# A change to a kernel

A Trainium2 kernel in raw Bass. Each change is traced through the code before it is run; then its result is given, and at the end why.

## The inputs

From the reference program:

~~~python
kernel_name = 'mk_adj_ffn_d1_adj_r2_af7ca8'
~~~

The reference program's inputs, by name, type and shape:

~~~text
x: float32 [16, 512, 128]
adj: int32 [16, 512, 512]
L0_gnn_W: float32 [128, 128]
L0_gnn_a: float32 [1, 256]
L0_ffn_Wr: float32 [128, 8]
L0_ffn_br: float32 [8]
L0_ffn_W1: float32 [8, 128, 256]
L0_ffn_b1: float32 [8, 256]
L0_ffn_W2: float32 [8, 256, 128]
L0_ffn_b2: float32 [8, 128]
L0_ffn_gamma: float32 [128]
L0_ffn_beta: float32 [128]
~~~

## The kernel

This version passes the check below. Parts that the changes do not touch are left out, as marked.

~~~python
from contextlib import ExitStack
import concourse.bass as bass
from concourse import mybir
F32 = mybir.dt.float32
F32R = mybir.dt.float32r
BF16 = mybir.dt.bfloat16
I32 = mybir.dt.int32
U32 = mybir.dt.uint32
ALU = mybir.AluOpType
ACT = mybir.ActivationFunctionType
AX_X = mybir.AxisListType.X
P = 128
MASKED = float(2**53)
ALPHA = 0.2
LN_EPS = 1e-5
CAPACITY_FACTOR = 1.25
TOP_K = 2
def batch_at(half, n):
    h = half + n // 2
    return 2 * h + n % 2, h, n % 2
def gat_moe_kernel(nc, x, adj, gnn_w, gnn_a, w_router, b_router, w1, b1, w2, b2, gamma, beta, out):
    B, N, D = x.shape
    E, _, F = w1.shape
    T = N // P
    FC = F // P
    KC = TOP_K * FC
    WHX = D + 3
    BANK = 512
# ... lines 29 to 33 left out
    with ExitStack() as ctx:
        def sb(name, shape, dt=F32):
            return ctx.enter_context(nc.sbuf_tensor(name, shape, dt))
        def psum(name, shape, dt=F32):
            return ctx.enter_context(nc.psum_tensor(name, shape, dt))
        def sem(name):
            return ctx.enter_context(nc.semaphore(name))
        x_all = sb("x_all", [P, B, T * D])
        x1_all = sb("x1_all", [P, B, T * D])
# ... lines 43 to 45 left out
        ones = sb("ones", [P, P])
# ... lines 47 to 58 left out
        whx = [sb(f"whx{i}", [P, T, WHX]) for i in range(3)]
        masked_even = sb("masked_even", [P, T, N])
        leaky = sb("leaky", [P, T, N])
        logit = sb("logit", [P, T, N])
        prob_t = sb("prob_t", [P, T, N])
        dst_max = sb("dst_max", [P, T])
        z_max = sb("z_max", [P, T])
        row_max = sb("row_max", [P, T])
        shift_pos = sb("shift_pos", [P, T])
        shift_neg = sb("shift_neg", [P, T])
        inv_sum = sb("inv_sum", [P, T])
        bn12 = [sb(f"bn12_{i}", [P, 2, T, 3]) for i in range(2)]
# ... lines 71 to 109 left out
        b2_spread = nc.dram_tensor("b2_spread", [B, D], F32, kind="Internal")
# ... lines 111 to 113 left out
        with ExitStack() as attention:
            def early(name, shape, dt=F32):
                return attention.enter_context(nc.sbuf_tensor(name, shape, dt))
# ... lines 117 to 135 left out
        av_ps = banks[:, 6:8, :].rearrange("p b (u n) -> p (b u) n", u=2)
# ... lines 137 to 149 left out
        s_dconst = sem("vector_constants")
# ... lines 151 to 164 left out
        s_shift = sem("row_shift_chain")
        s_leaky = sem("leaky_ready")
        s_logit = sem("logit_ready")
# ... lines 168 to 172 left out
        s_hexp = sem("h_exp_ready")
        s_x1p = sem("x1_part_ready")
        s_x1 = sem("x1_ready")
# ... lines 176 to 229 left out
        def in_range(half, n, last=B - 1):
            return not isinstance(half, int) or 0 <= 2 * half + n <= last
# ... lines 232 to 234 left out
        END = B - 2
        NORM_LAG = 5
        PAIRS = T // 2
        WARM = (0, 4, 4, 8)
        B2_FIRST = 4
        def past(half, b, k):
            return not isinstance(half, int) or b >= k
        def waits_met(engine):
            engine.sem_inc(s_met[engine.engine], 1)
# ... lines 244 to 246 left out
            def load_x(b):
                if b >= 4:
                    sp.wait_ge(s_x[b % 4], 16 * (b // 4))
                sp.dma_start(x_all[:, b, :].rearrange("p (t d) -> p t d", t=T), x_dram[b]).then_inc(s_x[b % 4], 16)
            def load_small():
                sp.dma_start(beta_less_one[:], beta.rearrange("(a d) -> a d", a=1).to_broadcast([P, D])).then_inc(s_gb, 16)
                sp.dma_start(gamma_bc[:], gamma.rearrange("(a d) -> a d", a=1).to_broadcast([P, D])).then_inc(s_gb, 16)
                sp.dma_start(wr_sb[:], w_router).then_inc(s_rw, 16)
                sp.dma_start(br_sb[:], b_router.rearrange("(a e) -> a e", a=1).to_broadcast([B, E])).then_inc(s_rw, 16)
                sp.dma_start(b1_sb[:], b1).then_inc(s_rw, 16)
                sp.dma_start(b2_sb[:], b2).then_inc(s_rw, 16)
# ... lines 258 to 269 left out
            def load_w1(b):
                par = b % 2
                if b >= 2:
                    sp.wait_ge(s_hid_ps, KC * (b - 1))
                for k in range(TOP_K):
                    e = sp.value_load(top_idx[b:b + 1, k:k + 1], min_val=0, max_val=E - 1)
                    sp.dma_start(w1_pair[par][:, k].bitcast(F32), w1_parts[:, e].bitcast(F32)).then_inc(s_w1[par], 16)
            def load_w2(b):
                par = b % 2
                if b >= 2:
                    sp.wait_ge(s_w2, TOP_K * (b - 1))
                for k in range(TOP_K):
                    e = sp.value_load(top_idx[b:b + 1, k:k + 1], min_val=0, max_val=E - 1)
                    sp.dma_start(w2r[par][:, k, :, :], w2[e].rearrange("(c p) d -> p c d", p=P)).then_inc(s_w2r[par], 16)
# ... lines 284 to 308 left out
        def _(pool):
# ... lines 310 to 317 left out
            def load_adj(b):
                if b >= 2:
                    pool.wait_ge(s_mask, b - 1)
                nc.gpsimd.dma_start(adj_sb[b % 2][:], adj_dram[b]).then_inc(s_adj[b % 2], 16)
            def norms(b):
                first, second = b < B, 0 <= b - NORM_LAG <= END
                kinds = slice(0 if first else 1, 2 if second else 1)
                bn, rstd = bn12[b % 2], rstd12[b % 4]
                if b >= 1:
                    pool.wait_ge(s_norm, 2 * b)
                if first:
                    if b >= 4:
                        pool.wait_ge(s_wh, T * (b - 3))
                    pool.wait_ge(s_bn1, PAIRS * b + PAIRS)
                if second:
                    c = b - NORM_LAG
                    if c >= 1:
                        pool.wait_ge(s_n2, 2 * c)
                    if c >= 2:
                        pool.wait_ge(s_x2, T * (c - 1))
                    pool.wait_ge(s_bn2, PAIRS * c + PAIRS)
                nc.gpsimd.tensor_scalar(var12[:, kinds, :], bn[:, kinds, :, 2], 1.0 / D, LN_EPS, ALU.mult,
                                        ALU.add).then_inc(s_norm, 1)
                if second:
                    nc.gpsimd.tensor_scalar(nm2[:], bn[:, 1, :, 1], -1.0, 0.0, ALU.mult, ALU.add).then_inc(s_n2, 1)
                pool.wait_ge(s_norm, 2 * b + 1)
                nc.gpsimd.tensor_tensor(rstd[:, kinds, :], var12[:, kinds, :],
                                        minus_half[:].unsqueeze(1).to_broadcast([P, 2, T])[:, kinds, :],
                                        ALU.pow).then_inc(s_norm, 1)
                if second:
                    pool.wait_ge(s_norm, 2 * b + 2)
                    pool.wait_ge(s_n2, 2 * c + 1)
                    nc.gpsimd.tensor_tensor(nb2[b % 2][:], nm2[:], rstd[:, 1, :], ALU.mult).then_inc(s_n2, 1)
            def scale_x2(b):
                c = b + NORM_LAG
                pool.wait_ge(s_x1, b + 1)
                pool.wait_ge(s_xt_ps, b + 1)
                pool.wait_ge(s_n2, 2 * b + 2)
                for t in range(T):
                    tile = slice(t * D, (t + 1) * D)
                    nc.gpsimd.tensor_scalar(x_all[:, b, tile], x1_all[:, b, tile], rstd12[c % 4][:, 1, t:t + 1],
                                            nb2[c % 2][:, t:t + 1], ALU.mult, ALU.add).then_inc(s_x2, 1)
            def split_w1_lo(part):
                es = slice(part * E // 4, (part + 1) * E // 4)
                pool.wait_ge(s_w1hi, part + 1)
                nc.gpsimd.tensor_tensor(w1_parts[:, es, 1, :], w1_parts[:, es, 1, :].bitcast(F32),
                                        w1_parts[:, es, 0, :].bitcast(F32), ALU.subtract).then_inc(s_w1lo, 1)
            def norm2_last_tile(t):
                pool.wait_ge(s_mv2, t + 1)
                nc.gpsimd.tensor_scalar(veps2[:, t:t + 1], mv2[:, t, 1:2], LN_EPS, 1.0, ALU.add, ALU.mult).then_inc(s_n2e, 1)
                pool.wait_ge(s_n2e, 1 + 2 * t)
                nc.gpsimd.tensor_tensor(rstd2[:, t:t + 1], veps2[:, t:t + 1], minus_half[:, t:t + 1],
                                        ALU.pow).then_inc(s_n2e, 1)
            def step(n):
                if 0 <= n + 3 <= END + NORM_LAG:
                    norms(n + 3)
                if 0 <= n - 2 <= END:
                    scale_x2(n - 2)
                if 0 <= n + 4 <= B - 1:
                    load_adj(n + 4)
            load_adj(0)
            load_adj(1)
            norms(0)
            norms(1)
            load_adj(2)
            norms(2)
            load_adj(3)
            for n in range(B + 1):
                step(n)
                if 5 <= n < 9:
                    split_w1_lo(n - 5)
            for t in range(T):
                norm2_last_tile(t)
            pool.wait_ge(s_gb, 32)
            nc.gpsimd.tensor_scalar(beta_less_one[:], beta_less_one[:], -1.0, 1.0, ALU.add, ALU.mult).then_inc(s_const, 1)
            pool.wait_ge(s_const, 4)
            pool.wait_ge(s_idx, 1)
            e = pool.value_load(top_idx[0:1, 1:2], min_val=0, max_val=E - 1)
            pool.wait_ge(s_w1lo, 4)
            nc.gpsimd.tensor_copy(w1_pair[0][:, 1], w1_parts[:, e]).then_inc(s_pick[1], 1)
            pool.wait_ge(s_b2_row, 1)
            nc.gpsimd.dma_start(b2_spread[:, :], b2_rows[:]).then_inc(s_b2_out, 16)
            pool.wait_ge(s_b2_out, 16)
            for i, part in enumerate((slice(0, B2_FIRST), slice(B2_FIRST, B))):
                nc.gpsimd.dma_start(b2_mix[:, part, :], b2_spread[part, :].rearrange("(a b) d -> a b d", a=1).to_broadcast(
                    [P, part.stop - part.start, D])).then_inc(s_b2mix[i], 16)
            def norm3(half, n):
# ... lines 405 to 411 left out
                waits_met(pool)
                nc.gpsimd.tensor_scalar(veps3[:], mv3[par][:, :, 1], LN_EPS, 1.0, ALU.add, ALU.mult).then_inc(s_pch3, 1)
                nc.gpsimd.tensor_scalar(nm3[:], mv3[par][:, :, 0], -1.0, 0.0, ALU.mult, ALU.add).then_inc(s_pch3, 1)
                pool.wait_ge(s_pch3, base + 2)
                nc.gpsimd.tensor_tensor(rstd3[par][:], veps3[:], minus_half[:], ALU.pow).then_inc(s_pch3, 1)
                pool.wait_ge(s_pch3, base + 3)
                nc.gpsimd.tensor_tensor(nb3[par][:], nm3[:], rstd3[par][:], ALU.mult).then_inc(s_pch3, 1)
            def step2(half, n):
                if in_range(half, n):
                    norm3(half, n)
# ... lines 422 to 433 left out
        def _(dve):
            nc.vector.memset(ones[:], 1.0).then_inc(s_dconst, 1)
            for i in range(3):
                nc.vector.memset(whx[i][:], 1.0).then_inc(s_dconst, 1)
            dve.wait_ge(s_gw, 48)
            nc.vector.bn_stats(w_stats[:], gnn_w_sb[:]).then_inc(s_centre, 1)
            dve.wait_ge(s_centre, 1)
            nc.vector.bn_aggr(w_mean[:], w_stats[:]).then_inc(s_centre, 1)
            dve.wait_ge(s_centre, 2)
            nc.vector.tensor_scalar(gnn_w_centred[:], gnn_w_sb[:], w_mean[:, 0:1], None, ALU.subtract).then_inc(s_centre, 1)
            def stats1(b):
                dve.wait_ge(s_x[b % 4], 16 * (b // 4) + 16)
                if b >= 2:
                    dve.wait_ge(s_norm, 2 * (b - 1))
                for t in range(0, T, 2):
                    nc.vector.bn_stats(bn12[b % 2][:, 0, t:t + 2, :].rearrange("p t k -> p (t k)"),
                                       x_all[:, b, t * D:(t + 2) * D].rearrange("p (t d) -> p d t", t=2)).then_inc(s_bn1, 1)
            def make_mask(b):
                dve.wait_ge(s_adj[b % 2], 16 * (b // 2) + 16)
                nc.vector.tensor_scalar(mask[:], adj_sb[b % 2][:], 0.0, -MASKED, ALU.is_le, ALU.mult).then_inc(s_mask, 1)
            def masked_max(b, t):
                if t == 0:
                    dve.wait_ge(s_mask, b + 1)
                    dve.wait_ge(s_dst, b + 1)
                nc.vector.tensor_tensor_reduce(out=masked_dst[b % 2][:, t, :], in0=mask[:, t, :], in1=dst_ps, scale=1.0,
                                               scalar=-3e38, op0=ALU.add, op1=ALU.max,
                                               accum_out=dst_max[:, t:t + 1]).then_inc(s_md, 1)
            def shift_max(b):
                dve.wait_ge(s_md, T * b + T)
                nc.vector.tensor_tensor(z_max[:], whx[b % 3][:, :, 1], dst_max[:], ALU.add).then_inc(s_shift, 1)
            def shift_row(b):
                dve.wait_ge(s_shift, 4 * b + 1)
                nc.vector.scalar_tensor_tensor(out=row_max[:], in0=z_max[:], scalar=ALPHA, in1=z_max[:], op0=ALU.mult,
                                               op1=ALU.max).then_inc(s_shift, 1)
            def shift_low(b):
                dve.wait_ge(s_shift, 4 * b + 2)
                if b >= 1:
                    dve.wait_ge(s_leaky, T * b)
                nc.vector.scalar_tensor_tensor(out=shift_neg[:], in0=whx[b % 3][:, :, 1], scalar=ALPHA, in1=row_max[:],
                                               op0=ALU.mult, op1=ALU.subtract).then_inc(s_shift, 1)
            def shift_high(b):
                dve.wait_ge(s_shift, 4 * b + 2)
                nc.vector.tensor_tensor(shift_pos[:], whx[b % 3][:, :, 1], row_max[:], ALU.subtract).then_inc(s_shift, 1)
            def logits(b, t):
                if t == 0:
                    dve.wait_ge(s_shift, 4 * b + 4)
                dve.wait_ge(s_leaky, T * b + t + 1)
                if b >= 1:
                    dve.wait_ge(s_lt, T * (b - 1) + t + 1)
                nc.vector.scalar_tensor_tensor(out=logit[:, t, :], in0=masked_dst[b % 2][:, t, :],
                                               scalar=shift_pos[:, t:t + 1], in1=leaky[:, t, :],
                                               op0=ALU.add, op1=ALU.max).then_inc(s_logit, 1)
            def invert_sums(b):
                if b >= 1:
                    dve.wait_ge(s_hatt, T * b)
                dve.wait_ge(s_av, T * b + T)
                nc.vector.reciprocal(inv_sum[:], av_ps[:, :, D]).then_inc(s_inv, 1)
            def residual_pos(b):
                dve.wait_ge(s_hatt, T * b + T)
                nc.vector.scalar_tensor_tensor(out=x1_part[:], in0=h_att[:].rearrange("p t d -> p (t d)"), scalar=0.0,
                                               in1=x_all[:, b, :], op0=ALU.max, op1=ALU.add).then_inc(s_x1p, 1)
            def residual_neg(b):
                dve.wait_ge(s_hexp, b + 1)
                dve.wait_ge(s_x1p, b + 1)
                nc.vector.scalar_tensor_tensor(out=x1_all[:, b, :], in0=h_exp[:], scalar=1.0, in1=x1_part[:],
                                               op0=ALU.min, op1=ALU.add).then_inc(s_x1, 1)
            def stats2(b):
                dve.wait_ge(s_x1, b + 1)
                if b >= 2:
                    dve.wait_ge(s_n2, 2 * (b - 1))
                for t in range(0, T, 2):
                    nc.vector.bn_stats(bn12[(b + NORM_LAG) % 2][:, 1, t:t + 2, :].rearrange("p t k -> p (t k)"),
                                       x1_all[:, b, t * D:(t + 2) * D].rearrange("p (t d) -> p d t", t=2)).then_inc(s_bn2, 1)
            def scale_x2_last(t):
                tile = slice(t * D, (t + 1) * D)
                dve.wait_ge(s_n2e, 2 + 2 * t)
                nc.vector.tensor_scalar(x_all[:, B - 1, tile], x1_all[:, B - 1, tile], mv2[:, t, 0:1], rstd2[:, t:t + 1],
                                        ALU.subtract, ALU.mult).then_inc(s_x2e, 1)
            def step(n):
                if 0 <= n - 2 <= END:
                    residual_neg(n - 2)
                if 0 <= n + 4 <= B - 1:
                    stats1(n + 4)
                if 0 <= n <= B - 1:
                    shift_low(n)
                if 0 <= n - 2 <= END:
                    stats2(n - 2)
                if 0 <= n <= B - 1:
                    shift_high(n)
                if 0 <= n + 1 <= B - 1:
                    masked_max(n + 1, 0)
                if 0 <= n <= B - 1:
                    logits(n, 0)
                if 0 <= n <= B - 1:
                    logits(n, 1)
                if 0 <= n - 1 <= END:
                    invert_sums(n - 1)
                if 0 <= n + 1 <= B - 1:
                    masked_max(n + 1, 1)
                if 0 <= n <= B - 1:
                    logits(n, 2)
                if 0 <= n + 1 <= B - 1:
                    masked_max(n + 1, 2)
                if 0 <= n <= B - 1:
                    logits(n, 3)
                if 0 <= n + 1 <= B - 1:
                    masked_max(n + 1, 3)
                if 0 <= n - 1 <= END:
                    residual_pos(n - 1)
                if 0 <= n + 1 <= B - 1:
                    shift_max(n + 1)
                if 0 <= n + 2 <= B - 1:
                    make_mask(n + 2)
                if 0 <= n + 1 <= B - 1:
                    shift_row(n + 1)
            stats1(0)
            stats1(1)
            make_mask(0)
            stats1(2)
            for t in range(T):
                masked_max(0, t)
            shift_max(0)
            make_mask(1)
            shift_row(0)
            stats1(3)
            for n in range(B + 1):
                step(n)
            def split_x2t_lo(half, n):
                b, h, par = batch_at(half, n)
                if past(half, b, 2):
                    dve.wait_ge(s_hid_ps, KC * (b - 1))
                dve.wait_ge(s_hi, b + 1)
                nc.vector.tensor_tensor(x2t_lo[par][:], x2t_all[:, b, :], x2t_hi[par][:].bitcast(F32),
                                        ALU.subtract).then_inc(s_x2lo, 1)
            def invert_tile(t):
                b = B - 1
                if t == 0:
                    dve.wait_ge(s_hatt, T * b)
                dve.wait_ge(s_av, T * b + t + 1)
                nc.vector.reciprocal(inv_sum[:, t:t + 1], last_av_ps[t][:, D:D + 1]).then_inc(s_inv, 1)
            def residual_pos_tile(t):
                b, tile = B - 1, slice(t * D, (t + 1) * D)
                dve.wait_ge(s_hatt, T * b + t + 1)
                nc.vector.scalar_tensor_tensor(out=x1_part[:, tile], in0=h_att[:, t, :], scalar=0.0,
                                               in1=x_all[:, b, tile], op0=ALU.max, op1=ALU.add).then_inc(s_x1p, 1)
            def residual_neg_tile(t):
                b, tile = B - 1, slice(t * D, (t + 1) * D)
                dve.wait_ge(s_hexp, b + t + 1)
                dve.wait_ge(s_x1p, b + t + 1)
                nc.vector.scalar_tensor_tensor(out=x1_all[:, b, tile], in0=h_exp[:, tile], scalar=1.0,
                                               in1=x1_part[:, tile], op0=ALU.min, op1=ALU.add).then_inc(s_x1, 1)
            def stats_tile(t):
                b, tile = B - 1, slice(t * D, (t + 1) * D)
                dve.wait_ge(s_x1, b + t + 1)
                nc.vector.bn_stats(bn2[:, t, :], x1_all[:, b, tile]).then_inc(s_bn2e, 1)
            def aggregate_tile(t):
                dve.wait_ge(s_bn2e, t + 1)
                nc.vector.bn_aggr(mv2[:, t, :], bn2[:, t, :]).then_inc(s_mv2, 1)
# ... lines 592 to 614 left out
            def link(ins):
                rc[0] += 1
                ins.then_inc(s_rdve, 1)
                dve.wait_ge(s_rdve, rc[0])
            def row_softmax(src, dst, s, n_act):
                link(nc.vector.reduce_max(s[:, 0:1], src, AX_X))
                link(nc.vector.tensor_scalar(s[:, 1:2], s[:, 0:1], -1.0, None, ALU.mult))
                dve.wait_ge(s_ract, n_act)
                link(nc.vector.reciprocal(s[:, 3:4], s[:, 2:3]))
                link(nc.vector.tensor_scalar(dst, r_exp[:], s[:, 3:4], None, ALU.mult))
# ... lines 625 to 679 left out
            def add_b2(half, n):
                b, h, par = batch_at(half, n)
                if isinstance(half, int) and b == B2_FIRST:
                    dve.wait_ge(s_b2mix[1], 16)
                nc.vector.tensor_tensor(x_all[:, b, :].rearrange("p (t d) -> p t d", t=T),
                                        x_all[:, b, :].rearrange("p (t d) -> p t d", t=T),
                                        b2_mix[:, b, :].unsqueeze(1).to_broadcast([P, T, D]), ALU.add).then_inc(s_x2b, 1)
            def add_beta(half, n):
                b, h, par = batch_at(half, n)
                nc.vector.tensor_tensor(x1_all[:, b, :].rearrange("p (t d) -> p t d", t=T),
                                        x1_all[:, b, :].rearrange("p (t d) -> p t d", t=T),
                                        beta_less_one[:].unsqueeze(1).to_broadcast([P, T, D]), ALU.add).then_inc(s_x1b, 1)
            def sum_z(half, n):
                b, h, par = batch_at(half, n)
                dve.wait_ge(s_y, b + 1)
                dve.wait_ge(s_x2b, b + 1)
                if past(half, b, 2):
                    dve.wait_ge(s_zn, T * (b - 1))
                waits_met(dve)
                nc.vector.tensor_tensor(zs[par], y_ps[par], x_all[:, b, :], ALU.add).then_inc(s_z, 1)
            def stats3(half, n):
                b, h, par = batch_at(half, n)
                dve.wait_ge(s_z, b + 1)
                if past(half, b, 1):
                    dve.wait_ge(s_mv3, T * b)
                waits_met(dve)
                for t in range(T):
                    nc.vector.bn_stats(bn3[:, t, :], zs[par][:, t * D:(t + 1) * D]).then_inc(s_bn3, 1)
            def aggregate3(half, n):
                b, h, par = batch_at(half, n)
                dve.wait_ge(s_bn3, T * b + T)
                if past(half, b, 2):
                    dve.wait_ge(s_pch3, 4 * (b - 1))
                waits_met(dve)
                for t in range(T):
                    nc.vector.bn_aggr(mv3[par][:, t, :], bn3[:, t, :]).then_inc(s_mv3, 1)
            def scale_gamma(half, n):
                b, h, par = batch_at(half, n)
                dve.wait_ge(s_zn, T * b + T)
                if past(half, b, 1):
                    dve.wait_ge(s_o, b)
                waits_met(dve)
                nc.vector.tensor_tensor(zg.rearrange("p (t d) -> p t d", t=T), zn[par].rearrange("p (t d) -> p t d", t=T),
                                        gamma_bc[:].unsqueeze(1).to_broadcast([P, T, D]), ALU.mult).then_inc(s_zg, 1)
            def finish(half, n):
                b, h, par = batch_at(half, n)
                if past(half, b, 2):
                    dve.wait_ge(s_store[par], 16 * h)
                dve.wait_ge(s_zg, b + 1)
                dve.wait_ge(s_x1b, b + 1)
                waits_met(dve)
                nc.vector.tensor_tensor(out_sb[par], zg, x1_all[:, b, :], ALU.add).then_inc(s_o, 1)
# ... lines 732 to 759 left out
            def gamma_tile(t):
                par, tile = 1, slice(t * D, (t + 1) * D)
                nc.vector.scalar_tensor_tensor(out=zn[par][:, tile], in0=last_y_ps[t], scalar=mv3[par][:, t, 0:1],
                                               in1=gamma_bc[:], op0=ALU.subtract, op1=ALU.mult).then_inc(s_zg_last, 1)
            def out_tile(t):
                b, par, tile = B - 1, 1, slice(t * D, (t + 1) * D)
                dve.wait_ge(s_zg_last, t + 1)
                dve.wait_ge(s_pow_last, 2 * t + 2)
                if t == 0:
                    dve.wait_ge(s_store[par], 16 * (b // 2))
                    dve.wait_ge(s_x1b, b + 1)
                nc.vector.scalar_tensor_tensor(out=out_sb[par][:, tile], in0=zn[par][:, tile],
                                               scalar=rstd3[par][:, t:t + 1], in1=x1_all[:, b, tile], op0=ALU.mult,
                                               op1=ALU.add).then_inc(s_o_last, 1)
            def last_stats(t):
                b, par = B - 1, (B - 1) % 2
                if t == 0:
                    dve.wait_ge(s_mv3, T * (B - 1))
                    dve.wait_ge(s_pch3, 4 * (b - 1))
                dve.wait_ge(s_y_last, t + 1)
                nc.vector.bn_stats(bn3[:, t, :], last_y_ps[t]).then_inc(s_bn3_last, 1)
                dve.wait_ge(s_bn3_last, t + 1)
                nc.vector.bn_aggr(mv3[par][:, t, :], bn3[:, t, :]).then_inc(s_mv3_last, 1)
# ... lines 783 to 806 left out
        def _(act):
            def copy_xnt(b):
                act.wait_ge(s_xt_ps, b + 1)
                if b >= 1:
                    act.wait_ge(s_wh_ps, b)
                nc.scalar.copy(xnt[:], tr_ps).then_inc(s_xt, 1)
            def copy_wh(b):
                act.wait_ge(s_wh_ps, b + 1)
                if b < 3:
                    act.wait_ge(s_dconst, 4)
                else:
                    act.wait_ge(s_av, T * (b - 2))
                    act.wait_ge(s_shift, 4 * (b - 2))
                act.wait_ge(s_norm, 2 * b + 2)
                for t in range(T):
                    nc.scalar.activation(whx[b % 3][:, t, 0:D + 2], wh_ps[:, t, 0:D + 2], ACT.Copy,
                                         scale=rstd12[b % 4][:, 0, t:t + 1]).then_inc(s_wh, 1)
            def leaky_part(b, t):
                if t == 0:
                    act.wait_ge(s_shift, 4 * b + 3)
                if b >= 1:
                    act.wait_ge(s_logit, T * (b - 1) + t + 1)
                nc.scalar.activation(leaky[:, t, :], masked_dst[b % 2][:, t, :], ACT.Identity,
                                     bias=shift_neg[:, t:t + 1], scale=ALPHA).then_inc(s_leaky, 1)
            def normalize(b):
                act.wait_ge(s_inv, b + 1)
                if b >= 1:
                    act.wait_ge(s_hexp, b)
                    act.wait_ge(s_x1p, b)
                for t in range(T):
                    nc.scalar.activation(h_att[:, t, :], av_ps[:, t, 0:D], ACT.Copy,
                                         scale=inv_sum[:, t:t + 1]).then_inc(s_hatt, 1)
            def exp_h(b):
                act.wait_ge(s_hatt, T * b + T)
                if b >= 1:
                    act.wait_ge(s_x1, b)
                nc.scalar.activation(h_exp[:], h_att[:].rearrange("p t d -> p (t d)"), ACT.Exp).then_inc(s_hexp, 1)
            def last_normalize(t):
                b = B - 1
                if t == 0:
                    act.wait_ge(s_hexp, b)
                    act.wait_ge(s_x1p, b)
                    act.wait_ge(s_x1, b)
                act.wait_ge(s_inv, b + t + 1)
                nc.scalar.activation(h_att[:, t, :], last_av_ps[t][:, 0:D], ACT.Copy,
                                     scale=inv_sum[:, t:t + 1]).then_inc(s_hatt, 1)
                act.wait_ge(s_hatt, T * b + t + 1)
                nc.scalar.activation(h_exp[:, t * D:(t + 1) * D], h_att[:, t, :], ACT.Exp).then_inc(s_hexp, 1)
            def probs(b, t):
                act.wait_ge(s_lt, T * b + t + 1)
                if b >= 1:
                    act.wait_ge(s_av, T * (b - 1) + t + 1)
                nc.scalar.activation(prob_t[:, t, :], lt_ps[t % 2], ACT.Exp).then_inc(s_prob, 1)
            def copy_x2t(b):
                act.wait_ge(s_x2t_ps, b + 1)
                nc.scalar.activation(x2t_all[:, b, :], tr_ps, ACT.Copy, accum_out=x2_sum[:, b:b + 1]).then_inc(s_x2t, 1)
            def split_w1_hi(part):
                es = slice(part * E // 4, (part + 1) * E // 4)
                act.wait_ge(s_w1raw, 16)
                nc.scalar.copy(w1_parts[:, es, 0, :], w1_parts[:, es, 1, :].bitcast(F32)).then_inc(s_w1hi, 1)
            def step(n):
                if 0 <= n - 1 <= END:
                    normalize(n - 1)
                if 0 <= n <= B - 1:
                    probs(n, 1)
                if 0 <= n - 1 <= END:
                    exp_h(n - 1)
                if 0 <= n + 2 <= B - 1:
                    copy_wh(n + 2)
                if 0 <= n <= B - 1:
                    probs(n, 2)
                if 0 <= n <= B - 1:
                    probs(n, 3)
                if 0 <= n + 1 <= B - 1:
                    leaky_part(n + 1, 0)
                if 0 <= n + 1 <= B - 1:
                    leaky_part(n + 1, 1)
                if 0 <= n - 2 <= END:
                    copy_x2t(n - 2)
                if 0 <= n + 1 <= B - 1:
                    leaky_part(n + 1, 2)
                if 0 <= n + 1 <= B - 1:
                    leaky_part(n + 1, 3)
                if 0 <= n + 3 <= B - 1:
                    copy_xnt(n + 3)
                if 0 <= n + 1 <= B - 1:
                    probs(n + 1, 0)
            def split_hi(half, n):
                b, h, par = batch_at(half, n)
                if not isinstance(half, int) or b >= 2:
                    act.wait_ge(s_hid_ps, KC * (b - 1))
                nc.scalar.copy(x2t_hi[par][:], x2t_all[:, b, :]).then_inc(s_hi, 1)
# ... lines 899 to 901 left out
            copy_wh(0)
            copy_xnt(1)
            copy_wh(1)
            for t in range(T):
                leaky_part(0, t)
            copy_xnt(2)
            probs(0, 0)
            for n in range(B - 1):
                step(n)
                if 4 <= n < 8:
                    split_w1_hi(n - 4)
            normalize(B - 2)
            probs(B - 1, 1)
            exp_h(B - 2)
            probs(B - 1, 2)
            last_normalize(0)
            probs(B - 1, 3)
            last_normalize(1)
# ... lines 920 to 936 left out
            nc.scalar.activation(r_exp[:], r_scaled[:], ACT.Exp, bias=r_neg[:],
                                 accum_out=r_s2[:, 2:3]).then_inc(s_ract, 1)
            nc.scalar.activation(top_exp[:], top_val[:, 0:TOP_K], ACT.Exp, bias=r_neg[:]).then_inc(s_ract, 1)
            act.wait_ge(s_rdve, router_steps["difference"])
            nc.scalar.activation(top_w[:, 1:2], top_w[:, 0:1], ACT.Exp).then_inc(s_ract, 1)
            act.wait_ge(s_ract, 4)
            nc.scalar.activation(r_exp[:], r_logit[:], ACT.Gelu).then_inc(s_ract, 1)
# ... lines 944 to 953 left out
            def apply_gelu(half, n):
                b, h, par = batch_at(half, n)
                if not isinstance(half, int) or b >= 2:
                    act.wait_ge(s_y, b - 1)
                for kc in range(KC):
                    k, c = kc // FC, kc % FC
                    act.wait_ge(s_hid_ps, KC * b + kc + 1)
                    nc.scalar.activation(hidden[par][:, kc, :], hid_ps[kc], ACT.Gelu,
                                         bias=b1_sel[:, c, bass.ds(b * TOP_K + k, 1)]).then_inc(s_hid, 1)
            def scale_w2(half, n):
                b, h, par = batch_at(half, n)
                act.wait_ge(s_w2r[par], 32 * h + 32)
                if not isinstance(half, int) or b >= 2:
                    act.wait_ge(s_y, b - 1)
                for k in range(TOP_K):
                    nc.scalar.activation(w2s[par][:, k], w2r[par][:, k], ACT.Copy,
                                         scale=gate_bc[:, bass.ds(b * TOP_K + k, 1)]).then_inc(s_w2, 1)
# ... lines 971 to 975 left out
            def step2(half, n):
                if in_range(half, n + 1):
                    apply_gelu(half, n + 1)
                if in_range(half, n + 3):
                    split_hi(half, n + 3)
                if in_range(half, n + 1):
                    scale_w2(half, n + 1)
                if in_range(half, n - 1, END - 1):
                    norm_z(half, n - 1)
# ... lines 985 to 990 left out
        def _(pe):
            def warm_up(times):
                for _ in range(times):
                    nc.tensor.matmul(lt_ps[0], ones[:], whx[0][:].rearrange("p t n -> p (t n)")[:, 0:N],
                                     start=True, stop=True)
            def transpose_x(b):
                if b >= 5:
                    pe.wait_ge(s_x2t, b - 4)
                if b >= 1:
                    pe.wait_ge(s_xt, b)
                pe.wait_ge(s_x[b % 4], 16 * (b // 4) + 16)
                for t in range(T):
                    last = nc.tensor.transpose(tr_ps[:, t * P:(t + 1) * P], x_all[:, b, t * D:(t + 1) * D], ident[:])
                last.then_inc(s_xt_ps, 1)
            def project(b):
                pe.wait_ge(s_xt, b + 1)
                if b >= 1:
                    pe.wait_ge(s_wh, T * b)
                for t in range(T):
                    last = nc.tensor.matmul(wh_ps[:, t, 0:D + 2], xnt[:, t * P:(t + 1) * P], wh_weights[:],
                                            start=True, stop=True)
                last.then_inc(s_wh_ps, 1)
            def spread_dst(b):
                pe.wait_ge(s_wh, T * b + T)
                if b >= 1:
                    pe.wait_ge(s_md, T * b)
                for t in range(T):
                    last = nc.tensor.transpose(dst_ps[:, t * P:(t + 1) * P], whx[b % 3][:, t, 0:1].to_broadcast([P, P]),
                                               ident[:])
                last.then_inc(s_dst, 1)
            def transpose_x2(b):
                if b == B - 1:
                    pe.wait_ge(s_x2e, T)
                else:
                    pe.wait_ge(s_x2, T * b + T)
                pe.wait_ge(s_xt, min(b + 5, B))
                if b >= 1:
                    pe.wait_ge(s_x2t, b)
                for t in range(T):
                    last = nc.tensor.transpose(tr_ps[:, t * P:(t + 1) * P], x_all[:, b, t * D:(t + 1) * D], ident[:])
                last.then_inc(s_x2t_ps, 1)
            def transpose_logits(b, t):
                pe.wait_ge(s_logit, T * b + t + 1)
                if T * b + t >= 2:
                    pe.wait_ge(s_prob, T * b + t - 1)
                for c in range(T):
                    last = nc.tensor.transpose(lt_ps[t % 2][:, c * P:(c + 1) * P], logit[:, t, c * P:(c + 1) * P],
                                               ident[:])
                last.then_inc(s_lt, 1)
            def attend(b, t):
                pe.wait_ge(s_prob, T * b + t + 1)
                if t == 0:
                    pe.wait_ge(s_wh, T * b + T)
                    if 1 <= b < B - 1:
                        pe.wait_ge(s_hatt, T * b)
                if t == 2 and b == B - 1:
                    pe.wait_ge(s_hatt, T * b)
                into = last_av_ps[t] if b == B - 1 else av_ps[:, t, :]
                for c in range(T):
                    last = nc.tensor.matmul(into[:, 0:D + 1], prob_t[:, t, c * P:(c + 1) * P],
                                            whx[b % 3][:, c, 2:WHX], start=(c == 0), stop=(c == T - 1))
                last.then_inc(s_av, 1)
            def step(n):
                if 0 <= n - 3 <= END:
                    transpose_x2(n - 3)
                if 0 <= n - 1 <= B - 1:
                    attend(n - 1, 3)
                if 0 <= n + 2 <= B - 1:
                    transpose_x(n + 2)
                if 0 <= n <= B - 1:
                    transpose_logits(n, 0)
                if 0 <= n <= B - 1:
                    transpose_logits(n, 1)
                if 0 <= n + 2 <= B - 1:
                    project(n + 2)
                if 0 <= n <= B - 1:
                    transpose_logits(n, 2)
                if 0 <= n <= B - 1:
                    attend(n, 0)
                if 0 <= n <= B - 1:
                    transpose_logits(n, 3)
                if 0 <= n <= B - 1:
                    attend(n, 1)
                if 0 <= n + 2 <= B - 1:
                    spread_dst(n + 2)
                if 0 <= n <= B - 1:
                    attend(n, 2)
            pe.wait_ge(s_dconst, 2)
            warm_up(1)
            pe.wait_ge(s_const, 1)
# ... lines 1081 to 1089 left out
            spread_dst(0)
            project(1)
            spread_dst(1)
            for n in range(B - 1):
                step(n)
            transpose_x2(B - 4)
            attend(B - 2, 3)
            transpose_logits(B - 1, 0)
            transpose_logits(B - 1, 1)
            transpose_logits(B - 1, 2)
            attend(B - 1, 0)
            transpose_logits(B - 1, 3)
            attend(B - 1, 1)
            attend(B - 1, 2)
            attend(B - 1, 3)
            def stay_warm(times):
                for _ in range(times):
                    nc.tensor.matmul(lt_ps[0], mask[:, 0, 0:P], mask[:, 1, :], start=True, stop=True)
# ... lines 1108 to 1122 left out
            pe.wait_ge(s_rdve, router_steps["weighted"])
            nc.tensor.matmul(r2_ps[0:B, 0:E], ones[0:B, 0:B], r_weight[:], start=True, stop=True).then_inc(s_rps, 1)
            stay_warm(WARM[3])
            pe.wait_ge(s_rdve, router_steps["onehot"])
# ... lines 1127 to 1129 left out
            def select_b1():
                pe.wait_ge(s_rdve, router_steps["transposed"])
                oh = onehot_t[:].rearrange("e b k -> e (b k)")
                for c in range(FC):
                    last = nc.tensor.matmul(r2_ps[:, 64 + c * B * TOP_K:64 + (c + 1) * B * TOP_K],
                                            b1_sb[:, c * P:(c + 1) * P], oh, start=True, stop=True)
                last.then_inc(s_rps, 1)
            def spread_gates():
                pe.wait_ge(s_rdve, router_steps["gated"])
                nc.tensor.matmul(r_ps[:, 64:64 + B * TOP_K], ones[0:B, :], w_diag[:].rearrange("b c k -> b (c k)"),
                                 start=True, stop=True).then_inc(s_rps, 1)
            def mix_b2():
                pe.wait_ge(s_rdve, router_steps["dense"])
                nc.tensor.matmul(r2_ps[0:B, 128:128 + D], w_dense_t[:], b2_sb[:], start=True, stop=True).then_inc(s_rps, 1)
# ... lines 1144 to 1174 left out
            def last_residual(t):
                nc.tensor.matmul(last_y_ps[t], ident[:], x_all[:, B - 1, t * D:(t + 1) * D], start=True, stop=False)
# ... lines 1177 to 1194 left out
            def step2(half, n):
                if in_range(half, n + 1):
                    hidden_part(half, n + 1)
                if in_range(half, n):
                    out_part(half, n)
# ... lines 1200 to 1203 left out
_INS = ['x', 'adj', 'L0_gnn_W', 'L0_gnn_a', 'L0_ffn_Wr', 'L0_ffn_br', 'L0_ffn_W1', 'L0_ffn_b1', 'L0_ffn_W2', 'L0_ffn_b2',
        'L0_ffn_gamma', 'L0_ffn_beta']
_OUTS = [((16, 512, 128), 'float32')]
def kernel(**inputs):
# ... lines 1208 to 1213 left out
    for name in _INS:
        a = _np.ascontiguousarray(inputs[name])
        arrays[f"in_{name}_dram"] = a
        args.append(nc.dram_tensor(f"in_{name}_dram", a.shape, _mybir.dt.from_np(a.dtype), kind="ExternalInput").ap())
    for i, (shape, dtype) in enumerate(_OUTS):
        dt = _mybir.dt.from_np(_np.dtype(dtype))
        args.append(nc.dram_tensor(f"out_{i}_dram", shape, dt, kind="ExternalOutput").ap())
# ... lines 1221 to 1224 left out
~~~

## The check

Each version is built for the chip and then run in the instruction-level simulator with its race detector on. The run must end, and the outputs must be finite and agree with the reference within bounds. A version can fail by a data race, a semaphore race, a deadlock, NaN or inf, wrong values, a read of memory that it has not written, or a refusal by the build. The simulator fills memory that was never written with NaN and refuses most reads of bytes that still belong to an earlier tile.

## Change 1, to the kernel above

~~~diff
--- before.py
+++ after.py
@@ -63,8 +63,9 @@
         prob_t = sb("prob_t", [P, T, N])
         dst_max = sb("dst_max", [P, T])
         z_max = sb("z_max", [P, T])
+        minus_one = sb("minus_one", [P, 1])
         row_max = sb("row_max", [P, T])
-        shift_pos = sb("shift_pos", [P, T])
+        shift_pos = [sb(f"shift_pos{i}", [P, T]) for i in range(2)]
         shift_neg = sb("shift_neg", [P, T])
         inv_sum = sb("inv_sum", [P, T])
         bn12 = [sb(f"bn12_{i}", [P, 2, T, 3]) for i in range(2)]
@@ -357,6 +358,9 @@
                     tile = slice(t * D, (t + 1) * D)
                     nc.gpsimd.tensor_scalar(x_all[:, b, tile], x1_all[:, b, tile], rstd12[c % 4][:, 1, t:t + 1],
                                             nb2[c % 2][:, t:t + 1], ALU.mult, ALU.add).then_inc(s_x2, 1)
+            def add_x(b):
+                pool.wait_ge(s_x1p, b + 1)
+                nc.gpsimd.tensor_tensor(x1_all[:, b, :], x1_part[:], x_all[:, b, :], ALU.add).then_inc(s_x1, 1)
             def split_w1_lo(part):
                 es = slice(part * E // 4, (part + 1) * E // 4)
                 pool.wait_ge(s_w1hi, part + 1)
@@ -369,12 +373,14 @@
                 nc.gpsimd.tensor_tensor(rstd2[:, t:t + 1], veps2[:, t:t + 1], minus_half[:, t:t + 1],
                                         ALU.pow).then_inc(s_n2e, 1)
             def step(n):
-                if 0 <= n + 3 <= END + NORM_LAG:
-                    norms(n + 3)
                 if 0 <= n - 2 <= END:
                     scale_x2(n - 2)
+                if 0 <= n - 1 <= END:
+                    add_x(n - 1)
                 if 0 <= n + 4 <= B - 1:
                     load_adj(n + 4)
+                if 0 <= n + 4 <= END + NORM_LAG:
+                    norms(n + 4)
             load_adj(0)
             load_adj(1)
             norms(0)
@@ -382,6 +388,7 @@
             load_adj(2)
             norms(2)
             load_adj(3)
+            norms(3)
             for n in range(B + 1):
                 step(n)
                 if 5 <= n < 9:
@@ -435,6 +442,7 @@
             nc.vector.memset(ones[:], 1.0).then_inc(s_dconst, 1)
             for i in range(3):
                 nc.vector.memset(whx[i][:], 1.0).then_inc(s_dconst, 1)
+            nc.vector.memset(minus_one[:], -1.0).then_inc(s_dconst, 1)
             dve.wait_ge(s_gw, 48)
             nc.vector.bn_stats(w_stats[:], gnn_w_sb[:]).then_inc(s_centre, 1)
             dve.wait_ge(s_centre, 1)
@@ -473,7 +481,7 @@
                                                op0=ALU.mult, op1=ALU.subtract).then_inc(s_shift, 1)
             def shift_high(b):
                 dve.wait_ge(s_shift, 4 * b + 2)
-                nc.vector.tensor_tensor(shift_pos[:], whx[b % 3][:, :, 1], row_max[:], ALU.subtract).then_inc(s_shift, 1)
+                nc.vector.tensor_tensor(shift_pos[b % 2][:], whx[b % 3][:, :, 1], row_max[:], ALU.subtract).then_inc(s_shift, 1)
             def logits(b, t):
                 if t == 0:
                     dve.wait_ge(s_shift, 4 * b + 4)
@@ -481,7 +489,7 @@
                 if b >= 1:
                     dve.wait_ge(s_lt, T * (b - 1) + t + 1)
                 nc.vector.scalar_tensor_tensor(out=logit[:, t, :], in0=masked_dst[b % 2][:, t, :],
-                                               scalar=shift_pos[:, t:t + 1], in1=leaky[:, t, :],
+                                               scalar=shift_pos[b % 2][:, t:t + 1], in1=leaky[:, t, :],
                                                op0=ALU.add, op1=ALU.max).then_inc(s_logit, 1)
             def invert_sums(b):
                 if b >= 1:
@@ -489,14 +497,13 @@
                 dve.wait_ge(s_av, T * b + T)
                 nc.vector.reciprocal(inv_sum[:], av_ps[:, :, D]).then_inc(s_inv, 1)
             def residual_pos(b):
+                if b >= 1:
+                    dve.wait_ge(s_x1, b)
                 dve.wait_ge(s_hatt, T * b + T)
-                nc.vector.scalar_tensor_tensor(out=x1_part[:], in0=h_att[:].rearrange("p t d -> p (t d)"), scalar=0.0,
-                                               in1=x_all[:, b, :], op0=ALU.max, op1=ALU.add).then_inc(s_x1p, 1)
-            def residual_neg(b):
                 dve.wait_ge(s_hexp, b + 1)
-                dve.wait_ge(s_x1p, b + 1)
-                nc.vector.scalar_tensor_tensor(out=x1_all[:, b, :], in0=h_exp[:], scalar=1.0, in1=x1_part[:],
-                                               op0=ALU.min, op1=ALU.add).then_inc(s_x1, 1)
+                nc.vector.scalar_tensor_tensor(out=x1_part[:], in0=h_exp[:], scalar=1.0,
+                                               in1=h_att[:].rearrange("p t d -> p (t d)"), op0=ALU.min,
+                                               op1=ALU.max).then_inc(s_x1p, 1)
             def stats2(b):
                 dve.wait_ge(s_x1, b + 1)
                 if b >= 2:
@@ -510,52 +517,52 @@
                 nc.vector.tensor_scalar(x_all[:, B - 1, tile], x1_all[:, B - 1, tile], mv2[:, t, 0:1], rstd2[:, t:t + 1],
                                         ALU.subtract, ALU.mult).then_inc(s_x2e, 1)
             def step(n):
+                if 0 <= n + 1 <= B - 1:
+                    masked_max(n + 1, 0)
+                if 0 <= n <= B - 1:
+                    logits(n, 0)
+                if 0 <= n <= B - 1:
+                    logits(n, 1)
                 if 0 <= n - 2 <= END:
-                    residual_neg(n - 2)
+                    stats2(n - 2)
                 if 0 <= n + 4 <= B - 1:
                     stats1(n + 4)
-                if 0 <= n <= B - 1:
-                    shift_low(n)
-                if 0 <= n - 2 <= END:
-                    stats2(n - 2)
-                if 0 <= n <= B - 1:
-                    shift_high(n)
                 if 0 <= n + 1 <= B - 1:
-                    masked_max(n + 1, 0)
-                if 0 <= n <= B - 1:
-                    logits(n, 0)
-                if 0 <= n <= B - 1:
-                    logits(n, 1)
+                    masked_max(n + 1, 1)
                 if 0 <= n - 1 <= END:
                     invert_sums(n - 1)
                 if 0 <= n + 1 <= B - 1:
-                    masked_max(n + 1, 1)
+                    masked_max(n + 1, 2)
+                if 0 <= n + 1 <= B - 1:
+                    masked_max(n + 1, 3)
+                if 0 <= n + 1 <= B - 1:
+                    shift_max(n + 1)
                 if 0 <= n <= B - 1:
                     logits(n, 2)
                 if 0 <= n + 1 <= B - 1:
-                    masked_max(n + 1, 2)
+                    shift_row(n + 1)
+                if 0 <= n + 1 <= B - 1:
+                    shift_low(n + 1)
+                if 0 <= n + 2 <= B - 1:
+                    make_mask(n + 2)
                 if 0 <= n <= B - 1:
                     logits(n, 3)
-                if 0 <= n + 1 <= B - 1:
-                    masked_max(n + 1, 3)
                 if 0 <= n - 1 <= END:
                     residual_pos(n - 1)
                 if 0 <= n + 1 <= B - 1:
-                    shift_max(n + 1)
-                if 0 <= n + 2 <= B - 1:
-                    make_mask(n + 2)
-                if 0 <= n + 1 <= B - 1:
-                    shift_row(n + 1)
+                    shift_high(n + 1)
             stats1(0)
             stats1(1)
             make_mask(0)
             stats1(2)
             for t in range(T):
                 masked_max(0, t)
+            stats1(3)
             shift_max(0)
             make_mask(1)
             shift_row(0)
-            stats1(3)
+            shift_low(0)
+            shift_high(0)
             for n in range(B + 1):
                 step(n)
             def split_x2t_lo(half, n):
@@ -834,19 +841,20 @@
                     act.wait_ge(s_hexp, b)
                     act.wait_ge(s_x1p, b)
                 for t in range(T):
-                    nc.scalar.activation(h_att[:, t, :], av_ps[:, t, 0:D], ACT.Copy,
+                    nc.scalar.activation(h_att[:, t, :], av_ps[:, t, 0:D], ACT.Identity, bias=ones[:, 0:1],
                                          scale=inv_sum[:, t:t + 1]).then_inc(s_hatt, 1)
             def exp_h(b):
                 act.wait_ge(s_hatt, T * b + T)
                 if b >= 1:
-                    act.wait_ge(s_x1, b)
-                nc.scalar.activation(h_exp[:], h_att[:].rearrange("p t d -> p (t d)"), ACT.Exp).then_inc(s_hexp, 1)
+                    act.wait_ge(s_x1p, b)
+                nc.scalar.activation(h_exp[:], h_att[:].rearrange("p t d -> p (t d)"), ACT.Exp,
+                                     bias=minus_one[:]).then_inc(s_hexp, 1)
             def last_normalize(t):
                 b = B - 1
                 if t == 0:
                     act.wait_ge(s_hexp, b)
                     act.wait_ge(s_x1p, b)
-                    act.wait_ge(s_x1, b)
+                    act.wait_ge(s_x1p, b)
                 act.wait_ge(s_inv, b + t + 1)
                 nc.scalar.activation(h_att[:, t, :], last_av_ps[t][:, 0:D], ACT.Copy,
                                      scale=inv_sum[:, t:t + 1]).then_inc(s_hatt, 1)
@@ -865,32 +873,32 @@
                 act.wait_ge(s_w1raw, 16)
                 nc.scalar.copy(w1_parts[:, es, 0, :], w1_parts[:, es, 1, :].bitcast(F32)).then_inc(s_w1hi, 1)
             def step(n):
+                if 0 <= n <= B - 1:
+                    leaky_part(n, 0)
+                if 0 <= n <= B - 1:
+                    leaky_part(n, 1)
+                if 0 <= n - 1 <= B - 1:
+                    probs(n - 1, 3)
+                if 0 <= n - 3 <= END:
+                    copy_x2t(n - 3)
+                if 0 <= n <= B - 1:
+                    leaky_part(n, 2)
+                if 0 <= n <= B - 1:
+                    probs(n, 0)
+                if 0 <= n + 2 <= B - 1:
+                    copy_xnt(n + 2)
+                if 0 <= n <= B - 1:
+                    leaky_part(n, 3)
                 if 0 <= n - 1 <= END:
                     normalize(n - 1)
+                if 0 <= n + 2 <= B - 1:
+                    copy_wh(n + 2)
                 if 0 <= n <= B - 1:
                     probs(n, 1)
                 if 0 <= n - 1 <= END:
                     exp_h(n - 1)
-                if 0 <= n + 2 <= B - 1:
-                    copy_wh(n + 2)
                 if 0 <= n <= B - 1:
                     probs(n, 2)
-                if 0 <= n <= B - 1:
-                    probs(n, 3)
-                if 0 <= n + 1 <= B - 1:
-                    leaky_part(n + 1, 0)
-                if 0 <= n + 1 <= B - 1:
-                    leaky_part(n + 1, 1)
-                if 0 <= n - 2 <= END:
-                    copy_x2t(n - 2)
-                if 0 <= n + 1 <= B - 1:
-                    leaky_part(n + 1, 2)
-                if 0 <= n + 1 <= B - 1:
-                    leaky_part(n + 1, 3)
-                if 0 <= n + 3 <= B - 1:
-                    copy_xnt(n + 3)
-                if 0 <= n + 1 <= B - 1:
-                    probs(n + 1, 0)
             def split_hi(half, n):
                 b, h, par = batch_at(half, n)
                 if not isinstance(half, int) or b >= 2:
@@ -902,18 +910,10 @@
             copy_wh(0)
             copy_xnt(1)
             copy_wh(1)
-            for t in range(T):
-                leaky_part(0, t)
-            copy_xnt(2)
-            probs(0, 0)
-            for n in range(B - 1):
+            for n in range(B):
                 step(n)
                 if 4 <= n < 8:
                     split_w1_hi(n - 4)
-            normalize(B - 2)
-            probs(B - 1, 1)
-            exp_h(B - 2)
-            probs(B - 1, 2)
             last_normalize(0)
             probs(B - 1, 3)
             last_normalize(1)
@@ -1054,27 +1054,27 @@
                 if 0 <= n - 3 <= END:
                     transpose_x2(n - 3)
                 if 0 <= n - 1 <= B - 1:
+                    attend(n - 1, 2)
+                if 0 <= n <= B - 1:
+                    transpose_logits(n, 0)
+                if 0 <= n + 2 <= B - 1:
+                    transpose_x(n + 2)
+                if 0 <= n - 1 <= B - 1:
                     attend(n - 1, 3)
                 if 0 <= n + 2 <= B - 1:
-                    transpose_x(n + 2)
-                if 0 <= n <= B - 1:
-                    transpose_logits(n, 0)
+                    project(n + 2)
                 if 0 <= n <= B - 1:
                     transpose_logits(n, 1)
-                if 0 <= n + 2 <= B - 1:
-                    project(n + 2)
+                if 0 <= n <= B - 1:
+                    attend(n, 0)
                 if 0 <= n <= B - 1:
                     transpose_logits(n, 2)
-                if 0 <= n <= B - 1:
-                    attend(n, 0)
-                if 0 <= n <= B - 1:
-                    transpose_logits(n, 3)
-                if 0 <= n <= B - 1:
-                    attend(n, 1)
                 if 0 <= n + 2 <= B - 1:
                     spread_dst(n + 2)
                 if 0 <= n <= B - 1:
-                    attend(n, 2)
+                    attend(n, 1)
+                if 0 <= n <= B - 1:
+                    transpose_logits(n, 3)
             pe.wait_ge(s_dconst, 2)
             warm_up(1)
             pe.wait_ge(s_const, 1)
@@ -1090,16 +1090,8 @@
             spread_dst(0)
             project(1)
             spread_dst(1)
-            for n in range(B - 1):
+            for n in range(B):
                 step(n)
-            transpose_x2(B - 4)
-            attend(B - 2, 3)
-            transpose_logits(B - 1, 0)
-            transpose_logits(B - 1, 1)
-            transpose_logits(B - 1, 2)
-            attend(B - 1, 0)
-            transpose_logits(B - 1, 3)
-            attend(B - 1, 1)
             attend(B - 1, 2)
             attend(B - 1, 3)
             def stay_warm(times):
~~~

### Trace

1. The hunks, in order.
 - Buffers: new `minus_one` [P,1]; `shift_pos` becomes two [P,T] buffers.
 - Pool: new `add_x` (reads `x1_part` and `x_all`, writes `x1_all`, increments `s_x1`). Pool `step` now runs scale_x2(n-2), add_x(n-1), load_adj(n+4), norms(n+4). `norms(3)` joins the prologue.
 - Vector: a fifth `s_dconst` increment. `shift_pos[b % 2]` in shift_high and logits. residual_pos becomes min then max, with waits on `s_x1` and `s_hexp`; residual_neg is removed. `step` and prologue are reordered.
 - Scalar: normalize adds `ones`; exp_h takes bias `minus_one` and waits on `s_x1p`; last_normalize swaps its `s_x1` wait; `step` and prologue are reordered, and the loop runs to B.
 - PE: `step` is reordered, the loop runs to B, and the unrolled tail is removed.

 Sizes: B=16, T=4, END=14, PAIRS=2.

2. Arithmetic. With h the attention output, `h_att` is now h+1 and `h_exp` is exp(h+1-1)=exp(h). `x1_part` = max(min(exp h, 1), h+1). For h>0 this is h+1; for h<0, exp h ≥ 1+h gives exp h. That is elu(h)+1. The old sum max(h,0)+x+min(exp h,1) carries the same +1, which `beta_less_one` removes. The last batch keeps the old formula: last_normalize still uses Copy, and its Exp has no bias. Both forms agree to fp32 rounding.

3. Legality. `nc.gpsimd.tensor_tensor(x1_all[:, b, :], x1_part[:], x_all[:, b, :], ALU.add)` touches only SBUF, so the PSUM ban on that engine is not hit. Identity with pointer bias and pointer scale is func(scale*in+bias) with [128,1] operands, as the Trainium skill's "ScalarE: Activation LUTs" allows. The growth is tens of bytes.

4. Is `minus_one` written before exp_h reads it? It is the fifth vector instruction, and no printed wait asks for `s_dconst` 5. exp_h(0) follows normalize(0), which waits `s_inv` 1, posted by invert_sums(0) much later on the same vector queue. The skill's PSUM page calls that queue strict FIFO, but issue order alone is not completion order. Between the two, shift_row and other vector instructions wait on completions of predecessors. The printed `pe.wait_ge(s_dconst, 2)`, with four increments on that semaphore, already depends on vector completions arriving in order. The same property covers memset 5 before `s_inv`. It also covers `act.wait_ge(s_dconst, 4)`, which could otherwise be met by increment 5 in place of 4. `ones` is covered by that wait. This remains a point to weigh, not a found fault.

5. Who else touches `x1_part`? residual_pos(b) writes it after `s_x1` ≥ b, so add_x(b-1) has read it. The last batch: residual_pos_tile(0) has no `s_x1` wait. Can it overwrite `x1_part` under add_x(14)? Vector step(16) runs stats2(14), whose `dve.wait_ge(s_x1, b + 1)` asks for 15, which is add_x(14). The tile functions are defined after that loop, so their calls come later. Ordered.

6. `s_x1` now has two incrementing engines. Pool posts 1..15, then vector posts 16..19 in residual_neg_tile, after its own wait for 15. Waits for at most 15 are met by pool alone, and stats_tile's waits for 16..19 need all earlier ones. No substitution is possible.

7. `h_att` and `h_exp`. normalize(b) waits `s_hexp` b and `s_x1p` b; exp_h(b) waits `s_x1p` b. The only batch readers are exp_h and residual_pos(b-1). Since residual_pos now reads `h_exp`, `s_x1p` is the right release. last_normalize waits 15 on both, so its lost `s_x1` wait protected nothing that still exists.

8. `x_all[b]` is overwritten by scale_x2(b). The residual read moved to add_x(b), and `pool.wait_ge(s_x1, b + 1)` is its completion. Transposes are covered by `s_xt_ps`, and the stats by the norm chain.

9. Norm buffers at n=8: norms(12) has c=7. It waits `s_wh` 36 (copy_wh(8), done in scalar step 6), `s_bn1` 26 (stats1(12), vector step 8), `s_n2` 14, `s_x2` 24 (scale_x2(5), pool step 7) and `s_bn2` 16 (stats2(7), vector step 9). `nb2[0]` was last read by scale_x2(5). scale_x2(6) in the same pool step uses `rstd12[11%4]` and `nb2[1]`, written by norms(11) a step earlier. The last is norms(19) at n=15, c=14, then scale_x2(14) at n=16. All are produced.

10. Shift chain. Order per batch is max, row, low, high, giving 4b+1..4b+4. shift_low(n+1) waits `s_leaky` 4(n+1), so `shift_neg` is free. `row_max` and `z_max` are rewritten only after their vector readers. copy_wh(n+2) waits `s_shift` 4n, which is shift_high(n-1), the last reader of that `whx`. masked_max(n+1) overwrites what leaky(n-1) read, and logits(n-1,3) has already waited for that.

11. Deadlock, prologue. Pool: load_adj(0), load_adj(1), norms(0), norms(1), load_adj(2) (`s_mask` 1), norms(2) (stats1(2), which needs `s_norm` 2), load_adj(3) (`s_mask` 2), norms(3) (`s_bn1` 8, `s_norm` 6). Vector reaches stats1(3) needing only `s_norm` 4, then make_mask(1). It closes. Scalar step 0 starts with leaky(0,0), needing `s_shift` 3, now posted in the vector prologue.

12. Deadlock, middle step n=8.
 - Vector masked_max(9,0) needs spread_dst(9), PE step 7, from copy_wh(9), scalar step 7, from norms(9), pool step 5.
 - logits(8,0..1) need leaky(8,0..1), which start scalar step 8. stats2(6) needs add_x(6), pool step 7.
 - invert_sums(7) needs `s_av` 32: attend(7,3). Before it PE runs transpose_x2(5), attend(7,2), transpose_logits(8,0), transpose_x(10). transpose_x(10) waits `s_x2t` 6, copy_x2t(5), placed after probs(7,3). All these are ready by logits(8,0).
 - shift_low(9) needs leaky(8,3), behind probs(8,0) and copy_xnt(10); both are already fed.
 - residual_pos(7) needs `s_x1` 7 (add_x(6)) and exp_h(7), behind copy_wh(10) (project(10), norms(10) from pool step 6) and probs(8,1). Neither needs anything later on vector.
 - PE attend(8,0) waits `s_hatt` 32, normalize(7), placed before copy_wh(10). spread_dst(10) waits `s_md` 36, masked_max(8,*), from vector step 7.
 - Pool norms(12) holds the queue until vector step 9 reaches stats2(7), which needs only masked_max(10,0), logits(9,0) and logits(9,1). None needs norms(12), first used by scalar step 10. No cycle.

13. Transposes share `tr_ps`: transpose_x(9), transpose_x2(5) (`s_xt` 10), transpose_x(10) (`s_x2t` 6, `s_xt` 10). Scalar copies in that order. The lt bank is guarded by `s_prob` 4b+t-1: transpose_logits(8,1) waits 32, probs(7,3), earlier in scalar step 8. av banks wait on `s_hatt`.

14. Tail. PE step(15) gives transpose_x2(12), attend(14,2), attend(14,3), transpose_logits(15,0..3), attend(15,0), attend(15,1), then the two kept calls. This is the removed set, with attend(15,0) and transpose_logits(15,2) swapped. attend(15,0) waits `s_prob` 61, after copy_x2t(12) on scalar, and its logits follow masked_max(15,3). The banks of `last_av_ps` are left out, but the candidates tr, wh and dst are drained by then. Scalar step(15) ends with normalize(14), probs(15,1), exp_h(14), probs(15,2), matching the removed lines. split_w1_hi(0) after scalar step 4 feeds pool's split_w1_lo(0) after step 5.

15. Weighing. No certain fault was found. The riskiest new access is exp_h's read of `minus_one`, closed by `act.wait_ge(s_inv, b + 1)` behind in-order vector completion. Next is `x1_part` crossing to pool, closed by the `s_x1` waits in residual_pos and stats2(14). Left-out load gating on SP could hide a cycle, but nothing printed suggests one. The forecast is a pass.

Verdict before the run: it passes the check (chance of passing: 84 in 100).

### Result

The version passed the check. It also gave the right result on a Trainium2 chip.

## Why change 1 passed

A near version failed with a data race:

~~~text
RaceCondition: Single-core race (core 0)
WRITE(shift_pos) without proper synchronization with prior op READ(shift_pos) which is DVE instruction #48, but this WRITE is only synchronized with DVE instructions through #45.
[cut]
~~~

From that version to this one:

~~~diff
--- before.py
+++ after.py
@@ -66,5 +66,5 @@
         minus_one = sb("minus_one", [P, 1])
         row_max = sb("row_max", [P, T])
-        shift_pos = sb("shift_pos", [P, T])
+        shift_pos = [sb(f"shift_pos{i}", [P, T]) for i in range(2)]
         shift_neg = sb("shift_neg", [P, T])
         inv_sum = sb("inv_sum", [P, T])
@@ -482,5 +482,5 @@
             def shift_high(b):
                 dve.wait_ge(s_shift, 4 * b + 2)
-                nc.vector.tensor_tensor(shift_pos[:], whx[b % 3][:, :, 1], row_max[:], ALU.subtract).then_inc(s_shift, 1)
+                nc.vector.tensor_tensor(shift_pos[b % 2][:], whx[b % 3][:, :, 1], row_max[:], ALU.subtract).then_inc(s_shift, 1)
             def logits(b, t):
                 if t == 0:
@@ -490,5 +490,5 @@
                     dve.wait_ge(s_lt, T * (b - 1) + t + 1)
                 nc.vector.scalar_tensor_tensor(out=logit[:, t, :], in0=masked_dst[b % 2][:, t, :],
-                                               scalar=shift_pos[:, t:t + 1], in1=leaky[:, t, :],
+                                               scalar=shift_pos[b % 2][:, t:t + 1], in1=leaky[:, t, :],
                                                op0=ALU.add, op1=ALU.max).then_inc(s_logit, 1)
             def invert_sums(b):
~~~

The most exposed place is `shift_pos`. The new vector order issues `shift_high(n + 1)` at the end of step n, with `logits(n, 3)` before it reading `shift_pos` as its scalar. `shift_high` waits only for `dve.wait_ge(s_shift, 4 * b + 2)`, the completion of `shift_row(n + 1)`, which is issued before `logits(n, 3)`. With one buffer nothing orders that read before the write.

The message says so: READ at DVE #48, the WRITE synchronized only through #45. Likely these are `logits(0, 3)` and `shift_row(1)` against `shift_high(1)`: in issue order the read is the third vector instruction after `shift_row(1)`.

The passing version writes `shift_pos[b % 2]`. The other buffer was last read by `logits(n - 1, 3)`, issued before `shift_row(n + 1)`, so the same wait covers it. The deciding rule, from the message, is that a later overwrite on the same engine, here Vector, needs a wait or an explicit drain reaching the read. In the kernel before the change, `shift_row(n + 1)` was issued after `logits(n, 3)`, so one buffer was enough.

The crossing of `x1_part` to Pool is kept by `dve.wait_ge(s_x1, b)` in `residual_pos`. Whether the single buffer would go wrong on a chip: not run.

The trace in hindsight. The forecast was right. Steps 5 to 8 close the residual path, but step 10 never tests `shift_pos`, the near version's fault.

False:
- Step 10, "the last reader of that `whx`": `attend(n-1, 3)` reads it later, covered by the `s_av` wait.
- Step 11, "needing only `s_norm` 4": also `s_x[3]` 16, behind `masked_max(0, 0)`'s `s_dst` 1.
- Step 12, "`s_md` 36, masked_max(8,*)": 40, `masked_max(9, 3)`, vector step 8. "needs only masked_max(10,0)...": also `add_x(7)`, ahead of `norms(12)` on Pool. "first used by scalar step 10": `scale_x2(7)`, Pool step 9, reads its results first.
- Step 14, "with attend(15,0) and transpose_logits(15,2) swapped": `attend(14, 3)`/`transpose_logits(15, 0)` and `attend(15, 1)`/`transpose_logits(15, 3)` swap too. "This is the removed set": `attend(14, 2)` is not in it; it ran in the old PE step(14).

The result settles the `minus_one` doubt for the checker, and the left-out banks and loads of steps 14 and 15.

To carry over. When a reordering moves an overwrite on one engine ahead to just behind the last read of the same buffer, check that a wait of that engine before the overwrite reaches that read or a later compute instruction of that engine, directly or through other engines' waits, that an explicit drain lies between, or that a second buffer moves the conflict back an iteration, to a read that the wait covers.
